# Seeding of the block inverse one pipeline step earlier, and the PI to PIF copy moved from GpSimd to ScalarE

A Trainium2 kernel in raw Bass, reviewed for correctness before it was run.

## The reference

~~~python
import numpy as np
import jax
import jax.numpy as jnp
def _softmax(x, axis=-1):
    return jax.nn.softmax(x, axis=axis)
def _gelu(x):
    return jax.nn.gelu(x, approximate=True)
def _silu(x):
    return jax.nn.silu(x)
def _sigmoid(x):
    return jax.nn.sigmoid(x)
def _layernorm(x, axis=-1, eps=1e-05):
    m = jnp.mean(x, axis=axis, keepdims=True)
    v = jnp.var(x, axis=axis, keepdims=True)
    return (x - m) / jnp.sqrt(v + eps)
def _scatter_add(tgt, idx, src, axis=0):
    return tgt.at[idx].add(src)
def _segment_sum(src, seg, n):
    return jax.ops.segment_sum(src, seg, n)
kernel_name = 'mk_recurrent_d1_jaxref_r4_32c6dc'
def setup_inputs(seed: int=0):
    np.random.seed(seed)
    _w = jnp.asarray
    def _L0_attn_setup():
        import jax, jax.numpy as jnp
        import numpy as np
        H, D = (8, 128)
        HID = 256
        K = 4
        EPS_QK = 1e-06
        EPS_NORM = 1e-05
        def short_conv(x, w):
            k = w.shape[-1]
            xp = jnp.pad(x, ((0, 0), (k - 1, 0), (0, 0)))
            xc = jnp.transpose(xp, (0, 2, 1))
            y = jax.lax.conv_general_dilated(xc, w, window_strides=(1,), padding='VALID', feature_group_count=w.shape[0])
            return jax.nn.silu(jnp.transpose(y, (0, 2, 1)))
        def _rmsn(t, eps):
            return t * jax.lax.rsqrt(jnp.mean(t * t, axis=-1, keepdims=True) + eps)
        key = jax.random.key(seed)
        ks = jax.random.split(key, 16)
        s = 0.02
        inp = {'x': jax.random.normal(ks[0], (2, 256, HID), dtype=jnp.float32), 'Wq': jax.random.normal(ks[1], (H * D, HID), dtype=jnp.float32) * s, 'Wk': jax.random.normal(ks[2], (H * D, HID), dtype=jnp.float32) * s, 'Wv': jax.random.normal(ks[3], (H * D, HID), dtype=jnp.float32) * s, 'wq_conv': jax.random.normal(ks[4], (H * D, 1, K), dtype=jnp.float32) * 0.3, 'wk_conv': jax.random.normal(ks[5], (H * D, 1, K), dtype=jnp.float32) * 0.3, 'wv_conv': jax.random.normal(ks[6], (H * D, 1, K), dtype=jnp.float32) * 0.3, 'Wfa': jax.random.normal(ks[7], (D, HID), dtype=jnp.float32) * s, 'Wfb': jax.random.normal(ks[8], (H * D, D), dtype=jnp.float32) * s, 'Wb': jax.random.normal(ks[9], (H, HID), dtype=jnp.float32) * s, 'Wga': jax.random.normal(ks[10], (D, HID), dtype=jnp.float32) * s, 'Wgb': jax.random.normal(ks[11], (H * D, D), dtype=jnp.float32) * s, 'A_log': jnp.log(jax.random.uniform(ks[12], (H,), minval=1.0, maxval=16.0, dtype=jnp.float32)), 'dt_bias': jnp.zeros((H, D), dtype=jnp.float32), 'o_norm_w': jnp.ones((D,), dtype=jnp.float32), 'Wo': jax.random.normal(ks[13], (HID, H * D), dtype=jnp.float32) * s}
        return inp
    _L0_attn_in = _L0_attn_setup()
    def _L0_ffn_setup():
        import math
        import jax, jax.numpy as jnp
        import numpy as np
        CAPACITY_FACTOR = 1.25
        key = jax.random.key(seed)
        ks = jax.random.split(key, 5)
        B, S, H, F, E = (4, 1024, 256, 256, 32)
        scale_in = 1.0 / math.sqrt(H)
        scale_mid = 1.0 / math.sqrt(F)
        return {'x': jax.random.normal(ks[0], (B, S, H), dtype=jnp.float32), 'w_router': jax.random.normal(ks[1], (H, E), dtype=jnp.float32) * scale_in, 'w_gate': jax.random.normal(ks[2], (E, H, F), dtype=jnp.float32) * scale_in, 'w_up': jax.random.normal(ks[3], (E, H, F), dtype=jnp.float32) * scale_in, 'w_down': jax.random.normal(ks[4], (E, F, H), dtype=jnp.float32) * scale_mid}
    _L0_ffn_in = _L0_ffn_setup()
    _d = {'L0_attn_x': _L0_attn_in['x'], 'L0_attn_Wq': _L0_attn_in['Wq'], 'L0_attn_Wk': _L0_attn_in['Wk'], 'L0_attn_Wv': _L0_attn_in['Wv'], 'L0_attn_wq_conv': _L0_attn_in['wq_conv'], 'L0_attn_wk_conv': _L0_attn_in['wk_conv'], 'L0_attn_wv_conv': _L0_attn_in['wv_conv'], 'L0_attn_Wfa': _L0_attn_in['Wfa'], 'L0_attn_Wfb': _L0_attn_in['Wfb'], 'L0_attn_Wb': _L0_attn_in['Wb'], 'L0_attn_Wga': _L0_attn_in['Wga'], 'L0_attn_Wgb': _L0_attn_in['Wgb'], 'L0_attn_A_log': _L0_attn_in['A_log'], 'L0_attn_dt_bias': _L0_attn_in['dt_bias'], 'L0_attn_o_norm_w': _L0_attn_in['o_norm_w'], 'L0_attn_Wo': _L0_attn_in['Wo'], 'L0_ffn_w_router': _L0_ffn_in['w_router'], 'L0_ffn_w_gate': _L0_ffn_in['w_gate'], 'L0_ffn_w_up': _L0_ffn_in['w_up'], 'L0_ffn_w_down': _L0_ffn_in['w_down']}
    _x0 = _d['L0_attn_x']
    _d['L0_attn_x'] = jax.random.normal(jax.random.fold_in(jax.random.key(seed), 1), (8, 512, 256), dtype=_x0.dtype)
    del _x0
    return _d
def reference(L0_attn_x, L0_attn_Wq, L0_attn_Wk, L0_attn_Wv, L0_attn_wq_conv, L0_attn_wk_conv, L0_attn_wv_conv, L0_attn_Wfa, L0_attn_Wfb, L0_attn_Wb, L0_attn_Wga, L0_attn_Wgb, L0_attn_A_log, L0_attn_dt_bias, L0_attn_o_norm_w, L0_attn_Wo, L0_ffn_w_router, L0_ffn_w_gate, L0_ffn_w_up, L0_ffn_w_down):
    def _L0_attn_ref(x, Wq, Wk, Wv, wq_conv, wk_conv, wv_conv, Wfa, Wfb, Wb, Wga, Wgb, A_log, dt_bias, o_norm_w, Wo):
        import jax, jax.numpy as jnp
        import numpy as np
        H, D = (8, 128)
        HID = 256
        K = 4
        EPS_QK = 1e-06
        EPS_NORM = 1e-05
        def short_conv(x, w):
            k = w.shape[-1]
            xp = jnp.pad(x, ((0, 0), (k - 1, 0), (0, 0)))
            xc = jnp.transpose(xp, (0, 2, 1))
            y = jax.lax.conv_general_dilated(xc, w, window_strides=(1,), padding='VALID', feature_group_count=w.shape[0])
            return jax.nn.silu(jnp.transpose(y, (0, 2, 1)))
        def _rmsn(t, eps):
            return t * jax.lax.rsqrt(jnp.mean(t * t, axis=-1, keepdims=True) + eps)
        B, T, _ = x.shape
        scale = float(D) ** (-0.5)
        q = short_conv(x @ Wq.T, wq_conv).reshape(B, T, H, D)
        k = short_conv(x @ Wk.T, wk_conv).reshape(B, T, H, D)
        v = short_conv(x @ Wv.T, wv_conv).reshape(B, T, H, D)
        q = scale ** 2 * _rmsn(q, EPS_QK)
        k = scale * _rmsn(k, EPS_QK)
        a_logits = (x @ Wfa.T @ Wfb.T).reshape(B, T, H, D)
        g = -jnp.exp(A_log)[None, None, :, None] * jax.nn.softplus(a_logits + dt_bias)
        beta = jax.nn.sigmoid(x @ Wb.T)
        def step(S, inputs):
            q_t, k_t, v_t, g_t, b_t = inputs
            S = S * jnp.exp(g_t)[..., None]
            kv = jnp.einsum('bhd,bhdv->bhv', k_t, S)
            delta = b_t[..., None] * (v_t - kv)
            S = S + k_t[..., None] * delta[:, :, None, :]
            o = jnp.einsum('bhd,bhdv->bhv', q_t, S)
            return (S, o)
        tb = lambda t: jnp.moveaxis(t, 1, 0)
        S0 = jnp.zeros((B, H, D, D), dtype=x.dtype)
        _, o_t = jax.lax.scan(step, S0, (tb(q), tb(k), tb(v), tb(g), tb(beta)))
        out = jnp.moveaxis(o_t, 0, 1)
        gate = (x @ Wga.T @ Wgb.T).reshape(B, T, H, D)
        out = _rmsn(out, EPS_NORM) * o_norm_w * jax.nn.sigmoid(gate)
        return out.reshape(B, T, H * D) @ Wo.T
    def _L0_ffn_ref(x, w_router, w_gate, w_up, w_down):
        import math
        import jax, jax.numpy as jnp
        import numpy as np
        CAPACITY_FACTOR = 1.25
        B, S, H = x.shape
        E = w_gate.shape[0]
        T = B * S
        C = int(math.ceil(CAPACITY_FACTOR * T / E))
        xt = x.reshape(T, H)
        logits = xt @ w_router
        probs = jax.nn.softmax(logits, axis=-1)
        top1 = jnp.argmax(probs, axis=-1)
        gate = jnp.take_along_axis(probs, top1[:, None], axis=1)[:, 0]
        onehot = jax.nn.one_hot(top1, E, dtype=jnp.int32)
        pos = jnp.cumsum(onehot, axis=0)[jnp.arange(T), top1] - 1
        accepted = pos < C
        slot = jnp.where(accepted, top1 * C + pos, E * C)
        buf = jnp.zeros((E * C + 1, H), dtype=x.dtype).at[slot].set(xt)
        buf = buf[:E * C].reshape(E, C, H)
        g = jnp.einsum('ech,ehf->ecf', buf, w_gate)
        u = jnp.einsum('ech,ehf->ecf', buf, w_up)
        y = jnp.einsum('ecf,efh->ech', jax.nn.silu(g) * u, w_down)
        out_tok = y.reshape(E * C, H)[jnp.clip(slot, 0, E * C - 1)]
        out_tok = jnp.where(accepted[:, None], out_tok * gate[:, None], 0.0)
        return (xt + out_tok).reshape(B, S, H)
    x = L0_attn_x
    xn = _layernorm(x, axis=-1)
    s = _L0_attn_ref(xn, L0_attn_Wq, L0_attn_Wk, L0_attn_Wv, L0_attn_wq_conv, L0_attn_wk_conv, L0_attn_wv_conv, L0_attn_Wfa, L0_attn_Wfb, L0_attn_Wb, L0_attn_Wga, L0_attn_Wgb, L0_attn_A_log, L0_attn_dt_bias, L0_attn_o_norm_w, L0_attn_Wo)
    g = _silu(_L0_ffn_ref(xn, L0_ffn_w_router, L0_ffn_w_gate, L0_ffn_w_up, L0_ffn_w_down))
    x = x + s * g
    return x
_drawn_inputs = setup_inputs
def setup_inputs(seed=0):
    import zlib
    import numpy as np
    out = dict(_drawn_inputs(seed))
    spreads = {'L0_attn_dt_bias': (0.0, 0.8), 'L0_attn_o_norm_w': (1.0, 0.6)}
    factors = {'L0_attn_Wfa': 8.0,
     'L0_attn_Wfb': 8.0,
     'L0_attn_Wb': 8.0,
     'L0_attn_Wga': 8.0,
     'L0_attn_Wgb': 8.0,
     'L0_attn_A_log': 8.0,
     'L0_ffn_w_router': 8.0,
     'L0_ffn_w_gate': 8.0,
     'L0_ffn_w_up': 8.0,
     'L0_ffn_w_down': 8.0}
    for name, (base, spread) in spreads.items():
        noise = np.random.default_rng([zlib.crc32(name.encode()), seed]).standard_normal(out[name].shape)
        drawn = base * np.exp(spread * noise) if base else spread * noise
        out[name] = jnp.asarray(drawn.astype(out[name].dtype))
    for name, factor in factors.items():
        out[name] = (out[name] * factor).astype(out[name].dtype)
    return out
~~~

## The kernel before

This version passed the check below.

Parts that the change does not touch are left out, as marked.

~~~python
import concourse.bass as bass
from concourse import mybir
from contextlib import ExitStack
F32 = mybir.dt.float32
I32 = mybir.dt.int32
U32 = mybir.dt.uint32
ALU = mybir.AluOpType
ACT = mybir.ActivationFunctionType
AX = mybir.AxisListType
B, T, HID = 8, 512, 256
H, D, TAPS = 8, 128, 4
E, F = 32, 256
TOK = B * T
P = 128
KH = HID // P
NC = T // P
NT = TOK // P
SEQS = B * H
CAP = -(-TOK * 5 // (4 * E))
SLOTS = E * CAP
CAPB = CAP - P
HALF = P // 2
Q = 32
NB = P // Q
EPS_QK, EPS_NORM, EPS_LN = 1e-6, 1e-5, 1e-5
Q_EPS = EPS_NORM * float(D) ** 2
W_Q, W_K, W_V, W_F, W_G = 0, KH * D, 2 * KH * D, 3 * KH * D, 3 * KH * D + D
W_CONV = W_G + D
W_DT = W_CONV + 3 * TAPS
W_A = W_DT + 1
W_COLS = W_A + 1
O_COLS = HID + 1
C_ID = 0
C_TRI = C_ID + P
C_ONE = C_TRI + P
C_ID32 = C_ONE + P
C_LOW = C_ID32 + Q
C_REV = C_LOW + 5 * Q
C_TOK = C_REV + E
C_COLS = C_TOK + NT
M_DIAG = 0
M_LEV = P
M_COLS = M_LEV + 5 * HALF
# ... lines 44 to 66 left out
class Signal:
    def __init__(self, ctx, nc, name, per):
        self.sem = ctx.enter_context(nc.semaphore(name))
        self.per = per
    def at(self, n, k):
        return n * self.per + k
def stand(eng, passed):
    eng.sem_inc(passed, 1)
def hold(eng, signal, n, k):
# ... lines 76 to 79 left out
def build(nc, x, wpack, wopack, wsmall, wgate, wup, wdown, cst, msk, out, slots, ys):
    ctx = ExitStack()
    with ctx:
        def sb(name, shape, dt=F32):
            return ctx.enter_context(nc.sbuf_tensor(name, shape, dt))
        def bank(name):
            return ctx.enter_context(nc.psum_tensor(name, [P, 512], F32))
        def sig(name, per=1):
            return Signal(ctx, nc, name, per)
        C = sb("C", [P, C_COLS])
        M = sb("M", [P, M_COLS], I32)
        XN = sb("XN", [P, NT, HID])
        XT = sb("XT", [P, KH, TOK])
        ACC = sb("ACC", [P, NT, HID])
        FG = sb("FG", [P, 2, TOK])
        FA, GA = FG[:, 0, :], FG[:, 1, :]
        BETA = sb("BETA", [P, H, NT])
        ident = C[:, C_ID:C_ID + P]
        W = sb("W", [P, W_COLS])
        WO = sb("WO", [P, O_COLS])
        WOS = sb("WOS", [P, HID])
        NEGA = sb("NEGA", [P, 1])
        EXA = sb("EXA", [P, 1])
        Y = sb("Y", [P, 3, T])
        RAW = [sb(f"RAW{p}", [P, 2, T]) for p in range(2)]
        SQ = Y[:, 0:2, :]
        GABS = sb("GABS", [P, T])
        GREL = sb("GREL", [P, T])
        GU = sb("GU", [P, T])
        GL = sb("GL", [P, T])
        DEC = GL
        VR = GU
        KQ = [sb(f"KQ{p}", [P, 2, T]) for p in range(2)]
        MQ = [sb(f"MQ{p}", [P, NC, 2, P]) for p in range(2)]
        K5 = sb("K5", [P, NC, P])
        K6 = sb("K6", [HALF, NC, HALF])
        VS = [sb(f"VS{p}", [P, NC, P]) for p in range(2)]
        KST = sb("KST", [P, NC, P])
        SG = [sb(f"SG{p}", [P, T]) for p in range(2)]
        AT = [sb(f"AT{p}", [P, NC]) for p in range(2)]
        ZK = sb("ZK", [P, 2 * NC])
        ZQ = [sb(f"ZQ{p}", [P, NC]) for p in range(2)]
        CV = [sb(f"CV{p}", [P, NC]) for p in range(2)]
        RC = sb("RC", [P, NC])
        RI = sb("RI", [P, NC])
        EXPO = sb("EXPO", [P, 2 * NC])
        BI = sb("BI", [P, NC, Q])
        BT = sb("BT", [P, NC, Q])
        UU = sb("UU", [P, NC, Q])
        U5 = sb("U5", [P, NC, P])
        BU = sb("BU", [P, NC, HALF])
        B64 = BU[0:HALF, :, :]
        U6 = BU[HALF:P, :, :]
        PI = sb("PI", [P, NC, P])
        PIF = sb("PIF", [P, NC, P])
        ST = [sb(f"ST{p}", [P, P]) for p in range(2)]
        RV = sb("RV", [P, P])
        DL = sb("DL", [P, P])
        FY = sb("FY", [P, NC])
        FR = sb("FR", [P, NC])
        WS = sb("WS", [P, KH, 2 * P + E + H])
        XS = [t[:, 0:2, :].rearrange("p a (b d) -> p (a b) d", d=HID) for t in (KQ[0], RAW[1])]
        XC = [t[:, 0:2, :].rearrange("p a (b d) -> p (a b) d", d=HID) for t in (KQ[1], Y)]
        BST = sb("BST", [P, NC, 6])
        MV = sb("MV", [P, NC, 2])
        VE = sb("VE", [P, NC])
        RS = sb("RS", [P, NC])
        RL = VR[0:E + H, :]
        LG = RAW[0][:, :, :].rearrange("p a (b e) -> p (a b) e", e=E)
        R1 = KQ[0][:, :, :].rearrange("p a (b e) -> p (a b) e", e=E)
        R2 = Y[:, 0:2, :].rearrange("p a (b e) -> p (a b) e", e=E)
        ROW = sb("ROW", [P, 10, NT])
        GATE_ROW = 9
        flat_row = ROW[:, :, :].rearrange("p r t -> p (r t)")
        OSQ, GT = flat_row[:, 0:P], flat_row[:, P:2 * P]
        TOT = WS[:, :, :].rearrange("p k w -> p (k w)")[:, 0:T - NC * 2]
        SCI = sb("SCI", [P, NT], U32)
        GAI = sb("GAI", [P, NT], U32)
        PJ = [bank("PJ0"), bank("PJ1")]
        PL = [bank("PL0"), bank("PL1")]
        PR, PO, PV, PM = bank("PR"), bank("PO"), bank("PV"), bank("PM")
# ... lines 161 to 266 left out
        EW = [fg_flat[:, k * 1536:(k + 1) * 1536].rearrange("p (w k f) -> p w k f", w=3, k=KH) for k in range(4)]
        EX = [xt_flat[:, k * 512:(k + 1) * 512].rearrange("p (a d) -> p a d", a=2) for k in range(4)]
        def pair(at, width):
            return [xt_flat[:, at + p * width:at + (p + 1) * width] for p in range(2)]
        EXT = [t.rearrange("p (k c) -> p k c", k=KH) for t in pair(2048, KH * CAP)]
        EH = [t.rearrange("p (k c) -> p k c", k=KH) for t in pair(2048 + 2 * KH * CAP, KH * CAP)]
        ES = [t.rearrange("p (k c) -> p k c", k=KH) for t in pair(2048 + 4 * KH * CAP, KH * CAP)]
        EY = [t.rearrange("p (a d) -> p a d", a=2) for t in pair(2048 + 6 * KH * CAP, 2 * HID)]
        TB, GUB, YB = (PM, PV), ((PJ[0], PJ[1]), (PR, PO)), PL
        YG = FG[:, :, :].rearrange("p a (t d) -> p (a t) d", d=HID)
        FX = [RAW[0], KQ[0]]
        FX = [t[:, :, :].rearrange("p a (b d) -> p (a b) d", d=HID) for t in FX]
        FO = [t[:, 0:2, :].rearrange("p a (b d) -> p (a b) d", d=HID) for t in (KQ[1], Y)]
# ... lines 280 to 335 left out
        def _(pe):
# ... lines 337 to 381 left out
            def step(na, ni, nr, p):
# ... lines 383 to 442 left out
                def inverse_v(l):
# ... lines 444 to 447 left out
                    for c in range(NC):
                        last = mm(PV[:, c * Q:(c + 1) * Q], MQ[p][:, c, 0, :], BI[:, c, :], start=True, stop=True)
                    last.then_inc(vmm.sem, 1)
                def inverse_w(l):
                    hold(pe, umask, ni, l + 1)
                    hold(pe, btr, ni, l + 1)
                    for c in range(NC):
                        last = mm(PV[:, P + c * Q:P + (c + 1) * Q], PI[:, c, :], UU[:, c, :], start=True, stop=True)
                    last.then_inc(wmm.sem, 1)
                def neighbours_v():
                    hold(pe, bnew, ni, 6)
                    hold(pe, up5, ni, 4)
                    for c in range(NC):
                        last = mm(PV[:, c * Q:(c + 1) * Q], K5[:, c, :], BI[:, c, :], start=True, stop=True)
                    last.then_inc(vmm.sem, 1)
                def neighbours_w():
                    hold(pe, btr, ni, 6)
                    hold(pe, u5e, ni, 2)
                    for c in range(NC):
                        last = mm(PV[:, P + c * Q:P + (c + 1) * Q], U5[:, c, :], BT[:, c, :], start=True, stop=True)
                    last.then_inc(wmm.sem, 1)
                def halves_v():
                    hold(pe, b64, ni, 3)
# ... lines 471 to 473 left out
                    for c in range(NC):
                        last = mm(PV[HALF:P, c * HALF:(c + 1) * HALF], K6[:, c, :], B64[:, c, :], start=True, stop=True)
                    last.then_inc(vmm.sem, 1)
                def halves_w():
                    hold(pe, u6, ni, 1)
                    stand(pe, passed["pe"])
                    for c in range(NC):
                        last = mm(PV[0:HALF, 256 + c * HALF:256 + (c + 1) * HALF], U6[:, c, :],
                                  PIF[HALF:P, c, HALF:P], start=True, stop=True)
                    last.then_inc(wmm.sem, 1)
                def transpose_k():
                    hold(pe, ks, ni, 7)
# ... lines 486 to 496 left out
                def delta(c):
# ... lines 498 to 501 left out
                    else:
                        hold(pe, rv, nr, c)
                        rhs = RV[:, :]
                    mm(PR[:, P:2 * P], PIF[:, c, :], rhs, start=True, stop=True).then_inc(dmm.sem, 1)
                def state_out(c):
                    hold(pe, dl, nr, c + 1)
# ... lines 508 to 599 left out
        def _(act):
            A = nc.scalar.activation
            def copy_x(b, p):
                act.wait_ge(s_xc.sem, (b + 1) * NC)
                A(XN[:, bass.ds(b * NC, NC), :], XC[p], ACT.Copy).then_inc(s_xn.sem, 1)
            def transform(b, p, i):
                act.wait_ge(s_tr.sem, b + 1)
                A(XT[:, 1, bass.ds(b * T, T)], PJ[1][:, :], ACT.Copy).then_inc(s_xt1.sem, 1)
                act.wait_ge(s_rl.sem, b + 1)
                A(RL[:, :], PR[0:E + H, :], ACT.Copy).then_inc(s_rls.sem, 1)
                act.wait_ge(s_fa.sem, b + 1)
                A(FA[:, bass.ds(b * T, T)], PL[0][:, :], ACT.Copy).then_inc(s_far.sem, 1)
                if not (isinstance(b, int) and b == B - 1):
                    copy_x(b + 1, 1 - p)
# ... lines 614 to 621 left out
            def step(na, ni, nr, p):
# ... lines 623 to 625 left out
                def tap_zero(j):
                    hold(act, proj, na, j + 2)
                    if j == 0:
                        hold(act, ssum, na, 0)
                    A(Y[:, j, :], PJ[(j + 1) % 2][:, :], ACT.Copy,
                      scale=W[:, W_CONV + j * TAPS + TAPS - 1:W_CONV + j * TAPS + TAPS]).then_inc(tap.sem, 1)
                def deltas(c):
                    hold(act, dmm, nr, c + 1)
                    hold(act, omm, nr, c)
                    A(DL[:, :], PR[:, P:2 * P], ACT.Copy).then_inc(dl.sem, 1)
                def out_squares(c):
                    hold(act, omm, nr, c + 1)
                    hold(act, oss, nr, c)
                    A(OSQ, PM[:, 0:P], ACT.Square).then_inc(osq.sem, 1)
                def upper5():
                    hold(act, lev, ni, 7)
                    hold(act, mask, ni, 6)
                    hold(act, vmm, ni, -1)
                    for g in range(2):
                        lo = g * HALF
                        src = PL[1][lo:lo + Q, :].rearrange("p (c k i) -> p c k i", c=NC, k=2)
                        A(K5[lo:lo + Q, :, lo + Q:lo + 2 * Q], src[:, :, 0, g * Q:(g + 1) * Q], ACT.Copy
                          ).then_inc(up5.sem, 1)
                        A(MQ[p][lo:lo + Q, :, 1, lo + Q:lo + 2 * Q], src[:, :, 1, g * Q:(g + 1) * Q], ACT.Copy
                          ).then_inc(up5.sem, 1)
                def upper6():
                    hold(act, lev, ni, 8)
                    src = PL[0][0:HALF, :].rearrange("p (c k i) -> p c k i", c=NC, k=2)
                    A(K6[:, :, :], src[:, :, 0, :], ACT.Copy).then_inc(up6.sem, 1)
                    A(MQ[p][0:HALF, :, 1, HALF:P], src[:, :, 1, :], ACT.Copy).then_inc(up6.sem, 1)
                if a_:
                    act.preload_act_table_set("natural_log_exp_and_others")
# ... lines 658 to 683 left out
                    A(DEC[:, :], GREL[:, :], ACT.Exp, scale=NEGA[:, 0:1]).then_inc(dec.sem, 1)
                    hold(act, conv, na, 6)
                    hold(act, ktr, na, -1)
                    A(RAW[q][:, :, :], Y[:, 0:2, :], ACT.Silu).then_inc(silu.sem, 1)
                if r_: deltas(2)
                if r_: out_squares(2)
                if a_:
                    hold(act, silu, na, 1)
                    A(SQ, RAW[q][:, :, :], ACT.Square).then_inc(sq.sem, 1)
                    hold(act, conv, na, 9)
                    A(VR[:, :], Y[:, 2, :], ACT.Silu).then_inc(silu.sem, 1)
                if i_: upper5()
                if i_:
                    upper6()
                if r_: deltas(3)
                if r_: out_squares(3)
                if a_:
                    hold(act, vtr, na, 1)
                    hold(act, rinv, na, 1)
                    hold(act, dmm, na, -NC)
                    for c in range(NC):
                        A(VS[q][:, c, :], PJ[1][:, c * P:(c + 1) * P], ACT.Copy, scale=RI[:, c:c + 1]).then_inc(vsc.sem, 1)
                if a_:
                    hold(act, proj, na, 5)
                    hold(act, gt, na, -NC)
                    A(SG[q][:, :], PJ[0][:, :], ACT.Tanh, scale=0.5).then_inc(gate.sem, 1)
                if i_:
                    hold(act, ktr, ni, 1)
                    hold(act, smm, ni, 0)
                    A(KST[:, :, :].rearrange("p c d -> p (c d)"), PM[:, :], ACT.Copy).then_inc(kst.sem, 1)
            act.wait_ge(s_zero.sem, 1)
            act.wait_ge(s_idx.sem, 1)
            steps(act, step)
            def outputs(e, k, half):
                p = k % 2
                hold(act, e_yo[p], half, 0)
                act.wait_ge(e_ym.sem, e_ym.at(e, 1))
                A(EY[p][:, 0, :], YB[p][:, 0:HID], ACT.Copy).then_inc(e_y.sem, 1)
                A(EY[p][0:CAPB, 1, :], YB[p][0:CAPB, HID:2 * HID], ACT.Copy).then_inc(e_y.sem, 1)
                act.wait_ge(e_y.sem, e_y.at(e, 2))
                act.dma_start(ys[bass.ds(e * CAP, P), :], EY[p][:, 0, :]).then_inc(e_yo[p].sem, 16)
# ... lines 725 to 745 left out
            with act.Fori(1, B // 2) as i:
                final(i, 0, False)
                final(i, 1, False)
            for p in range(2):
                act.wait_ge(f_o[p].sem, f_o[p].at(B // 2, 0))
        @block.vector
        def _(dve):
            V = nc.vector
            V.memset(ACC[:, :, :], 0.0)
            for t in (MQ[0], MQ[1], K5, U5, PI):
                V.memset(t[:], 0.0)
            V.memset(B64, 0.0)
# ... lines 758 to 760 left out
            def statistics(b, p, i):
# ... lines 762 to 764 left out
                for c in range(NC):
                    dve.wait_ge(s_stats.sem, b * NC + c + 1)
                    stand(dve, passed["dve"])
                    V.bn_aggr(MV[:, c, :], BST[:, c, :]).then_inc(s_aggr.sem, 1)
                dve.wait_ge(s_aggr.sem, (b + 1) * NC)
                V.tensor_scalar(VE[:, :], MV[:, :, 1], EPS_LN, None, ALU.add).then_inc(s_var.sem, 1)
            def normalise(b, p):
# ... lines 772 to 774 left out
                for c in range(NC):
                    V.tensor_scalar(XC[p][:, c, :], XS[p][:, c, :], MV[:, c, 0:1], RS[:, c:c + 1], ALU.subtract, ALU.mult
                                    ).then_inc(s_xc.sem, 1)
            def transform(b, p, i):
# ... lines 779 to 796 left out
            dve.wait_ge(s_bt.sem, B)
            V.tensor_scalar(BETA[:, :, :], BETA[:, :, :], 0.5, 0.5, ALU.mult, ALU.add).then_inc(s_beta.sem, 1)
            dve.wait_ge(s_lg.sem, B)
            mx, km, se, pos, ok, slot, scat, gath, tmp, gt_ = (ROW[:, i, :] for i in range(GATE_ROW + 1))
            def over_e(row):
                return row.unsqueeze(2).broadcast_to([P, NT, E])
            link(V.tensor_reduce(mx, LG[:, :, :], AX.X, ALU.max))
            link(V.tensor_tensor(R1[:, :, :], LG[:, :, :], over_e(mx), ALU.is_equal))
            link(V.tensor_tensor(R1[:, :, :], R1[:, :, :],
                                 C[:, C_REV:C_REV + E].unsqueeze(1).broadcast_to([P, NT, E]), ALU.mult))
            link(V.tensor_reduce(km, R1[:, :, :], AX.X, ALU.max))
            V.tensor_tensor(R2[:, :, :], R1[:, :, :], over_e(km), ALU.is_equal).then_inc(s_oh.sem, 1)
# ... lines 809 to 816 left out
            for i in range(2):
                link(V.tensor_tensor(R1[:, i * hb:(i + 1) * hb, :].rearrange("p t e -> p (t e)"),
                                     R1[:, i * hb:(i + 1) * hb, :].rearrange("p t e -> p (t e)"), PL[i][:, :], ALU.add))
            link(V.tensor_tensor(R1[:, :, :], R1[:, :, :], R2[:, :, :], ALU.mult))
            link(V.tensor_reduce(pos, R1[:, :, :], AX.X, ALU.add))
            link(V.tensor_scalar(ok, pos, float(CAP), None, ALU.is_le))
            link(V.tensor_scalar(tmp, km, -float(CAP), float(SLOTS) - 1.0, ALU.mult, ALU.add))
            link(V.tensor_tensor(slot, tmp, pos, ALU.add))
            link(V.tensor_tensor(scat, slot, C[:, C_TOK:C_TOK + NT], ALU.subtract))
            link(V.tensor_tensor(scat, scat, ok, ALU.mult))
            link(V.tensor_tensor(scat, scat, C[:, C_TOK:C_TOK + NT], ALU.add))
            link(V.tensor_copy(SCI[:, :], scat))
# ... lines 829 to 831 left out
            link(V.tensor_reduce(se, LG[:, :, :], AX.X, ALU.add))
            link(V.reciprocal(gt_, se))
            V.tensor_tensor(gt_, gt_, ok, ALU.mult).then_inc(s_idx.sem, 1)
            def step(na, ni, nr, p):
                a_, i_, r_ = na is not None, ni is not None, nr is not None
                q = 1 - p
                def convolve(j):
                    src = PJ[(j + 1) % 2]
                    hold(dve, tap, na, j + 1)
                    for i, lag in enumerate((1, 2, 3)):
                        if i:
                            hold(dve, conv, na, 3 * j + i)
                        w = W_CONV + j * TAPS + TAPS - 1 - lag
                        V.scalar_tensor_tensor(Y[:, j, lag:T], src[:, 0:T - lag], W[:, w:w + 1], Y[:, j, lag:T],
                                               ALU.mult, ALU.add).then_inc(conv.sem, 1)
                def transpose_small(l, into_bt):
                    hold(dve, bnew, ni, l + 2)
                    for g in range(NB):
                        rows = slice(g * Q, (g + 1) * Q)
                        last = V.transpose(PI[rows, :, rows], BI[rows, :, :])
                    if into_bt:
                        last = V.transpose(BT[:, :, :].rearrange("p c q -> p (c q)"),
                                           BI[:, :, :].rearrange("p c q -> p (c q)"))
                    last.then_inc(btr.sem, 1)
                def inverse_first():
                    hold(dve, zk, ni, 3)
                    hold(dve, vmm, ni, -1)
                    V.tensor_tensor(BI[:, :, :], C[:, C_ID32:C_ID32 + Q].unsqueeze(1).broadcast_to([P, NC, Q]),
                                    CV[p][:, :].unsqueeze(2).broadcast_to([P, NC, Q]), ALU.mult).then_inc(bnew.sem, 1)
                    hold(dve, wmm, ni, -1)
                    hold(dve, pif, ni, 0)
                    transpose_small(-1, False)
                def inverse_u(l):
                    hold(dve, vmm, ni, l + 1)
                    low = C[:, C_LOW + l * Q:C_LOW + (l + 1) * Q].unsqueeze(1).broadcast_to([P, NC, Q])
                    V.tensor_tensor(UU[:, :, :], PV[:, 0:P].rearrange("p (c q) -> p c q", c=NC), low, ALU.mult
                                    ).then_inc(umask.sem, 1)
                def inverse_b(l):
                    hold(dve, wmm, ni, l + 1)
                    V.tensor_tensor(BI[:, :, :], BI[:, :, :], PV[:, P:2 * P].rearrange("p (c q) -> p c q", c=NC),
                                    ALU.subtract).then_inc(bnew.sem, 1)
                    transpose_small(l, l == 4)
                def merge(l):
                    s = 1 << l
                    hold(dve, lev, ni, l + 2)
                    if l:
                        hold(dve, tot, ni, l)
                    hold(dve, kq, ni, l + 1)
                    nb = T // (2 * s)
                    left = totals(l, p).rearrange("p (b u) -> p b u", u=2)[:, :, 0]
                    for a in range(2):
                        right = halves(KQ[p][:, a, :], l, 1)
                        i = V.tensor_tensor(right, right, left.unsqueeze(2).broadcast_to([P, nb, s]), ALU.mult)
                    i.then_inc(kq.sem, 1)
                def keep(l):
                    hold(dve, lev, ni, l + 2)
                    if l < 0:
                        hold(dve, omm, ni, -NC)
                        stand(dve, passed["dve"])
                        V.copy_predicated(MQ[p][:, :, 1, :],
                                          M[:, M_DIAG:M_DIAG + P].unsqueeze(1).broadcast_to([P, NC, P]),
                                          PL[1][:, :].rearrange("p (c i) -> p c i", c=NC)).then_inc(mask.sem, 1)
                        return
# ... lines 895 to 897 left out
                    hold(dve, mask, ni, l + 1)
                    stand(dve, passed["dve"])
                    V.copy_predicated(halves(MQ[p][:, :, :, :].rearrange("p c k i -> p (c k) i"), l, 1),
                                      m.unsqueeze(1).broadcast_to([P, 2 * NC, nb, s]),
                                      PL[l % 2][:, :].rearrange("p (a b s) -> p a b s", a=2 * NC, s=s)
                                      ).then_inc(mask.sem, 1)
                def next_state(c):
# ... lines 905 to 907 left out
                    else:
                        hold(dve, st, nr, c)
                        hold(dve, omm, nr, c)
                        V.scalar_tensor_tensor(ST[(c + 1) % 2][:, :], ST[c % 2][:, :], AT[q][:, c:c + 1],
                                               PR[:, 2 * P:3 * P], ALU.mult, ALU.add).then_inc(st.sem, 1)
                def right_side(c):
                    hold(dve, r1, nr, c)
                    hold(dve, dmm, nr, c)
                    V.tensor_tensor(RV[:, :], VS[q][:, c, :], PR[:, 0:P], ALU.subtract).then_inc(rv.sem, 1)
                def gated(c):
                    hold(dve, omm, nr, c + 1)
                    hold(dve, osq, nr, c + 1)
                    hold(dve, outm, nr, c)
                    V.scalar_tensor_tensor(GT, SG[q][:, c * P:(c + 1) * P], 1.0, PM[:, 0:P], ALU.add, ALU.mult
                                           ).then_inc(gt.sem, 1)
                def out_square(c):
                    hold(dve, outm, nr, c + 1)
                    V.tensor_scalar(FY[:, c:c + 1], PO[:, 128 + c:129 + c], ZQ[q][:, c:c + 1], 1.0 / D,
                                    ALU.add, ALU.mult).then_inc(fy.sem, 1)
                def accumulate(c):
                    hold(dve, outm, nr, c + 1)
                    hold(dve, fr, nr, c + 1)
                    dst = ACC[:, bass.ds(batch(nr) * NC + c, 1), :].rearrange("p a d -> p (a d)")
                    V.scalar_tensor_tensor(dst, PO[:, 256:512], FR[:, c:c + 1], dst, ALU.mult, ALU.add
                                           ).then_inc(acc.sem, 1)
                if i_: inverse_first()
                if a_:
                    hold(dve, nega, na, 1)
                    V.tensor_scalar(NEGA[:, :], EXA[:, :], -1.0, None, ALU.mult).then_inc(nega.sem, 1)
                if i_: merge(0); keep(-1); keep(0)
                if r_:
                    hold(dve, wo_ready, head(nr), 16)
                    hold(dve, outm, nr, 0)
                    V.tensor_scalar(WOS[:, :], WO[:, 0:HID], WO[:, HID:HID + 1], 0.5, ALU.mult, ALU.mult
                                    ).then_inc(wos.sem, 1)
                if i_: merge(1); inverse_u(0); keep(1)
                if a_:
                    hold(dve, gu, na, 1)
                    V.tensor_scalar(GABS[:, :], GU[:, :], 1.0, -1.0, ALU.add, ALU.add).then_inc(gr.sem, 1)
                if i_: inverse_b(0)
                if r_: next_state(0); gated(0)
                if i_: merge(2)
                if r_: right_side(1)
# ... lines 951 to 957 left out
                if i_: inverse_b(2)
                if r_: accumulate(0); next_state(1); gated(1)
                if i_: merge(4)
                if r_: right_side(2)
# ... lines 962 to 966 left out
                if i_: inverse_u(4)
                if r_: next_state(2); accumulate(1)
                if i_: inverse_b(4)
                if r_: gated(2)
                if i_: merge(6)
                if r_: right_side(3)
                if i_:
                    hold(dve, vmm, ni, 6)
                    for g in range(2):
                        lo = g * HALF
# ... lines 977 to 981 left out
                if a_:
                    hold(dve, ssum, na, 2)
                    hold(dve, rinv, na, 0)
                    V.tensor_scalar(ZK[:, :], PO[:, 136:136 + 2 * NC], D * EPS_QK, None, ALU.add).then_inc(zk.sem, 1)
                    hold(dve, zk, na, 1)
                    V.reciprocal(RC[:, :], ZK[:, 0:NC]).then_inc(zk.sem, 1)
                    hold(dve, zk, na, 2)
                    V.tensor_tensor(CV[q][:, :], RC[:, :],
                                    BETA[:, :, :].rearrange("p h t -> p (h t)")[:, bass.ds(na * NC, NC)], ALU.mult
                                    ).then_inc(zk.sem, 1)
                if i_:
                    hold(dve, wmm, ni, 6)
                    hold(dve, pif, ni, 1)
                    for g in range(2):
                        lo = g * HALF
                        V.tensor_scalar(PIF[lo:lo + Q, :, lo + Q:lo + 2 * Q],
                                        PV[lo:lo + Q, P:2 * P].rearrange("p (c q) -> p c q", c=NC), -1.0, None, ALU.mult
                                        ).then_inc(p5.sem, 1)
                    hold(dve, p5, ni, 1)
                    V.transpose(B64[Q:2 * Q, :, 0:Q], PIF[0:Q, :, Q:2 * Q]).then_inc(b64.sem, 1)
                if r_: out_square(2)
                if i_:
                    hold(dve, vmm, ni, 7)
                    V.tensor_copy(U6, PV[HALF:P, 0:256].rearrange("p (c q) -> p c q", c=NC)).then_inc(u6.sem, 1)
                if r_: gated(3)
                if a_:
                    hold(dve, silu, na, 1)
                    hold(dve, dec, na, 1)
                    hold(dve, omm, na, -NC)
                    V.tensor_tensor(KQ[q][:, :, :], RAW[q][:, :, :],
                                    DEC[:, :].unsqueeze(1).broadcast_to([P, 2, T]), ALU.mult).then_inc(kq.sem, 1)
                if r_: accumulate(2)
                if i_:
                    hold(dve, wmm, ni, 7)
                    V.tensor_scalar(PIF[0:HALF, :, HALF:P], PV[0:HALF, 256:512].rearrange("p (c q) -> p c q", c=NC),
                                    -1.0, None, ALU.mult).then_inc(p6.sem, 1)
                if r_: out_square(3)
                if a_:
                    hold(dve, fy, na, -NC)
                    V.tensor_scalar(ZQ[q][:, :], ZK[:, NC:2 * NC], Q_EPS, None, ALU.mult).then_inc(zq.sem, 1)
                if r_: accumulate(3)
            steps(dve, step)
            def slot_tokens(e, k):
                dve.wait_ge(e_tr.sem, e_tr.at(e, 1))
                hold(dve, e_gu, e, -2)
                V.tensor_copy(EXT[k % 2][:, :, :].rearrange("p k c -> p (k c)"), TB[k % 2][:, 0:KH * CAP]
                              ).then_inc(e_xt.sem, 1)
            def expert(e, k, i):
                p = k % 2
                if not (isinstance(e, int) and e == E - 1):
                    slot_tokens(e + 1, (k + 1) % 4)
                dve.wait_ge(e_gu.sem, e_gu.at(e, 2))
                dve.wait_ge(e_s.sem, e_s.at(e, 1))
                hold(dve, e_ym, e, -1)
                V.tensor_tensor(EH[p][:, :, :].rearrange("p k c -> p (k c)"),
                                ES[p][:, :, :].rearrange("p k c -> p (k c)"), GUB[p][1][:, 0:KH * CAP], ALU.mult
                                ).then_inc(e_h.sem, 1)
            slot_tokens(0, 0)
            experts(dve, expert)
            def last(b):
                p = b % 2
                dve.wait_ge(f_s.sem, f_s.at(b, 1))
                V.tensor_tensor(FO[p], FO[p], ACC[:, b * NC:(b + 1) * NC, :], ALU.mult).then_inc(f_v.sem, 1)
                dve.wait_ge(f_x[p].sem, f_x[p].at(b // 2, 16))
                dve.wait_ge(f_v.sem, f_v.at(b, 1))
                V.tensor_tensor(FO[p], FO[p], FX[p], ALU.add).then_inc(f_v.sem, 1)
            for b in range(B):
                dve.wait_ge(f_g[b].sem, 16 * NC)
                for t in range(b * NC, (b + 1) * NC):
                    i = V.scalar_tensor_tensor(XN[:, t, :], YG[:, t, :], gt_[:, t:t + 1], XN[:, t, :], ALU.mult, ALU.add)
                i.then_inc(f_p.sem, 1)
                if b:
# ... lines 1054 to 1056 left out
        def _(pool):
            G = nc.gpsimd
            pool.wait_ge(s_zero.sem, 1)
            def rstd(b, p, i):
                pool.wait_ge(s_var.sem, b + 1)
                hold(pool, s_xc, b * NC, 0)
                G.tensor_tensor(RS[:, :], VE[:, :], EXPO[:, NC:2 * NC], ALU.pow).then_inc(s_rstd.sem, 1)
            batches(pool, rstd)
            def scatter(quarter):
                if quarter == 0:
                    pool.wait_ge(s_idx.sem, 1)
                    pool.wait_ge(s_xn.sem, B)
                    pool.wait_ge(s_zd.sem, 32)
                for t in range(quarter * NT // 4, (quarter + 1) * NT // 4):
                    G.indirect_dma_start(slots[:, :], bass.IndirectOffsetOnAxis(SCI[:, t:t + 1], 0), XN[:, t, :], None
                                         ).then_inc(s_sc.sem, 16)
            def step(na, ni, nr, p):
                a_, i_, r_ = na is not None, ni is not None, nr is not None
                def suffix(l):
                    s = 1 << l
                    hold(pool, lev, ni, l + 2)
                    if l:
                        hold(pool, tot, ni, l)
                        hold(pool, ks, ni, l)
                    if l < 2:
                        hold(pool, kq, ni, 1)
                    pair = totals(l, p).rearrange("p (b u) -> p b u", u=2)
                    left = halves(RAW[p][:, 0, :], l, 0)
                    G.tensor_tensor(left, left, pair[:, :, 1].unsqueeze(2).broadcast_to([P, T // (2 * s), s]), ALU.mult
                                    ).then_inc(ks.sem, 1)
                    if l == 0:
                        hold(pool, kq, ni, 0)
                    if l == 6:
                        hold(pool, st, ni, -(NC - 1))
                    G.tensor_tensor(totals(l + 1, p), pair[:, :, 0], pair[:, :, 1], ALU.mult).then_inc(tot.sem, 1)
                def out_norm(c):
                    hold(pool, fy, nr, c + 1)
                    hold(pool, acc, nr, 0)
                    G.tensor_tensor(FR[:, c:c + 1], FY[:, c:c + 1], EXPO[:, NC:NC + 1], ALU.pow).then_inc(fr.sem, 1)
                if i_: suffix(0)
                if a_:
                    hold(pool, gr, na, 1)
                    G.tensor_tensor(GABS[:, :], GU[:, :], GABS[:, :], ALU.subtract).then_inc(gp.sem, 1)
                if i_: suffix(1)
                if a_:
                    hold(pool, gl, na, 1)
                    G.tensor_tensor(GREL[:, :], GREL[:, :], GL[:, :], ALU.add).then_inc(gp.sem, 1)
                if i_: suffix(2)
                if a_:
                    hold(pool, gp, na, 2)
                    G.tensor_tensor(GREL[:, :], GREL[:, :], GABS[:, :], ALU.add).then_inc(gp.sem, 1)
                if r_: out_norm(0)
                if i_: suffix(3); suffix(4)
                if r_: out_norm(1)
                if i_: suffix(5); suffix(6)
                if i_:
                    hold(pool, btr, ni, 6)
                    hold(pool, dmm, ni, 0)
                    stand(pool, passed["pool"])
                    G.tensor_copy(PIF[:, :, :], PI[:, :, :]).then_inc(pif.sem, 1)
                if a_:
                    hold(pool, zk, na, 1)
                    hold(pool, vsc, na, 0)
                    G.tensor_tensor(RI[:, :], ZK[:, 0:NC], EXPO[:, 0:NC], ALU.pow).then_inc(rinv.sem, 1)
                if r_: out_norm(2); out_norm(3)
                if a_ and isinstance(na, int):
                    scatter(na)
            steps(pool, step)
            for p in range(2):
                pool.wait_ge(e_yo[p].sem, e_yo[p].at(E // 2, 0))
            for t in range(NT):
                G.indirect_dma_start(YG[:, t, :], None, ys[:, :],
                                     bass.IndirectOffsetOnAxis(GAI[:, t:t + 1], 0)).then_inc(f_g[t // NC].sem, 16)
def kernel(L0_attn_x, L0_attn_Wq, L0_attn_Wk, L0_attn_Wv, L0_attn_wq_conv, L0_attn_wk_conv, L0_attn_wv_conv,
           L0_attn_Wfa, L0_attn_Wfb, L0_attn_Wb, L0_attn_Wga, L0_attn_Wgb, L0_attn_A_log, L0_attn_dt_bias,
# ... lines 1132 to 1162 left out
    }
    nc = bacc.Bacc("TRN2", target_bir_lowering=False, num_devices=1)
    aps = [nc.dram_tensor(n, v.shape, mybir.dt.from_np(v.dtype), kind="ExternalInput").ap() for n, v in arrays.items()]
    out = nc.dram_tensor("out_dram", (TOK, HID), F32, kind="ExternalOutput").ap()
    slots = nc.dram_tensor("slots_dram", (SLOTS + TOK, HID), F32, kind="Internal").ap()
    ys = nc.dram_tensor("expert_out_dram", (SLOTS, HID), F32, kind="Internal").ap()
# ... lines 1169 to 1172 left out
~~~

## The change

The change shortens the critical path at the head of each pipeline step. The seed of the triangular inverse (`inverse_first`) now runs at the tail of the step that produced its `CV`, so the next step's inverse can start at once. The copy of `PI` into `PIF` moves from GpSimd to ScalarE, right after `deltas(3)`, which frees the Pool queue for the `RI` and `out_norm` work. `accumulate(2)` is pulled ahead of the large `KQ` multiply so that the last output projection is released sooner.

~~~diff
--- before.py
+++ after.py
@@ -695,8 +695,12 @@
                 if i_: upper5()
                 if i_:
                     upper6()
                 if r_: deltas(3)
+                if i_:
+                    hold(act, btr, ni, 6)
+                    hold(act, dmm, ni, 0)
+                    A(PIF[:, :, :], PI[:, :, :], ACT.Copy).then_inc(pif.sem, 1)
                 if r_: out_squares(3)
                 if a_:
                     hold(act, vtr, na, 1)
                     hold(act, rinv, na, 1)
@@ -843,25 +847,25 @@
                             hold(dve, conv, na, 3 * j + i)
                         w = W_CONV + j * TAPS + TAPS - 1 - lag
                         V.scalar_tensor_tensor(Y[:, j, lag:T], src[:, 0:T - lag], W[:, w:w + 1], Y[:, j, lag:T],
                                                ALU.mult, ALU.add).then_inc(conv.sem, 1)
-                def transpose_small(l, into_bt):
-                    hold(dve, bnew, ni, l + 2)
+                def transpose_small(n, l, into_bt):
+                    hold(dve, bnew, n, l + 2)
                     for g in range(NB):
                         rows = slice(g * Q, (g + 1) * Q)
                         last = V.transpose(PI[rows, :, rows], BI[rows, :, :])
                     if into_bt:
                         last = V.transpose(BT[:, :, :].rearrange("p c q -> p (c q)"),
                                            BI[:, :, :].rearrange("p c q -> p (c q)"))
                     last.then_inc(btr.sem, 1)
                 def inverse_first():
-                    hold(dve, zk, ni, 3)
-                    hold(dve, vmm, ni, -1)
+                    hold(dve, zk, na, 3)
+                    hold(dve, vmm, na, -1)
                     V.tensor_tensor(BI[:, :, :], C[:, C_ID32:C_ID32 + Q].unsqueeze(1).broadcast_to([P, NC, Q]),
-                                    CV[p][:, :].unsqueeze(2).broadcast_to([P, NC, Q]), ALU.mult).then_inc(bnew.sem, 1)
-                    hold(dve, wmm, ni, -1)
-                    hold(dve, pif, ni, 0)
-                    transpose_small(-1, False)
+                                    CV[q][:, :].unsqueeze(2).broadcast_to([P, NC, Q]), ALU.mult).then_inc(bnew.sem, 1)
+                    hold(dve, wmm, na, -1)
+                    hold(dve, pif, na, 0)
+                    transpose_small(na, -1, False)
                 def inverse_u(l):
                     hold(dve, vmm, ni, l + 1)
                     low = C[:, C_LOW + l * Q:C_LOW + (l + 1) * Q].unsqueeze(1).broadcast_to([P, NC, Q])
                     V.tensor_tensor(UU[:, :, :], PV[:, 0:P].rearrange("p (c q) -> p c q", c=NC), low, ALU.mult
@@ -869,9 +873,9 @@
                 def inverse_b(l):
                     hold(dve, wmm, ni, l + 1)
                     V.tensor_tensor(BI[:, :, :], BI[:, :, :], PV[:, P:2 * P].rearrange("p (c q) -> p c q", c=NC),
                                     ALU.subtract).then_inc(bnew.sem, 1)
-                    transpose_small(l, l == 4)
+                    transpose_small(ni, l, l == 4)
                 def merge(l):
                     s = 1 << l
                     hold(dve, lev, ni, l + 2)
                     if l:
@@ -929,9 +933,8 @@
                     hold(dve, fr, nr, c + 1)
                     dst = ACC[:, bass.ds(batch(nr) * NC + c, 1), :].rearrange("p a d -> p (a d)")
                     V.scalar_tensor_tensor(dst, PO[:, 256:512], FR[:, c:c + 1], dst, ALU.mult, ALU.add
                                            ).then_inc(acc.sem, 1)
-                if i_: inverse_first()
                 if a_:
                     hold(dve, nega, na, 1)
                     V.tensor_scalar(NEGA[:, :], EXA[:, :], -1.0, None, ALU.mult).then_inc(nega.sem, 1)
                 if i_: merge(0); keep(-1); keep(0)
@@ -1002,24 +1005,24 @@
                 if r_: out_square(2)
                 if i_:
                     hold(dve, vmm, ni, 7)
                     V.tensor_copy(U6, PV[HALF:P, 0:256].rearrange("p (c q) -> p c q", c=NC)).then_inc(u6.sem, 1)
-                if r_: gated(3)
+                if r_: gated(3); accumulate(2)
                 if a_:
                     hold(dve, silu, na, 1)
                     hold(dve, dec, na, 1)
                     hold(dve, omm, na, -NC)
                     V.tensor_tensor(KQ[q][:, :, :], RAW[q][:, :, :],
                                     DEC[:, :].unsqueeze(1).broadcast_to([P, 2, T]), ALU.mult).then_inc(kq.sem, 1)
-                if r_: accumulate(2)
                 if i_:
                     hold(dve, wmm, ni, 7)
                     V.tensor_scalar(PIF[0:HALF, :, HALF:P], PV[0:HALF, 256:512].rearrange("p (c q) -> p c q", c=NC),
                                     -1.0, None, ALU.mult).then_inc(p6.sem, 1)
                 if r_: out_square(3)
                 if a_:
                     hold(dve, fy, na, -NC)
                     V.tensor_scalar(ZQ[q][:, :], ZK[:, NC:2 * NC], Q_EPS, None, ALU.mult).then_inc(zq.sem, 1)
+                    inverse_first()
                 if r_: accumulate(3)
             steps(dve, step)
             def slot_tokens(e, k):
                 dve.wait_ge(e_tr.sem, e_tr.at(e, 1))
@@ -1108,13 +1111,8 @@
                 if r_: out_norm(0)
                 if i_: suffix(3); suffix(4)
                 if r_: out_norm(1)
                 if i_: suffix(5); suffix(6)
-                if i_:
-                    hold(pool, btr, ni, 6)
-                    hold(pool, dmm, ni, 0)
-                    stand(pool, passed["pool"])
-                    G.tensor_copy(PIF[:, :, :], PI[:, :, :]).then_inc(pif.sem, 1)
                 if a_:
                     hold(pool, zk, na, 1)
                     hold(pool, vsc, na, 0)
                     G.tensor_tensor(RI[:, :], ZK[:, 0:NC], EXPO[:, 0:NC], ALU.pow).then_inc(rinv.sem, 1)
~~~

## The check

The check is the build for the chip, then a run in the instruction-level simulator with its race detector on. The run must end, and the outputs must be finite and agree with the reference within bounds. The ways it can end:

A. it passes
B. a data race: two accesses to the same memory (SBUF, PSUM or DRAM) that nothing orders, a PSUM bank conflict among them
C. a semaphore race: a wait that different increments can meet, or an increment or clear that is not ordered with a wait and can change what the wait sees
D. deadlock or hang: instructions wait on each other for ever, whether the build finds the cycle, the simulator stops, or the run times out
E. NaN or inf turns up in an output or on the way
F. wrong values: finite, but they differ from the reference by more than the check allows
G. a read of memory that was never written or still holds another tile's data, or an access out of bounds
H. the build refuses the kernel: no space, an operand or instruction that the hardware rules do not allow, or a check of the builder such as low-precision accumulation
I. the chip stops the program with an error

## The review, before the run

The stage offsets come first. `VS[q]` is written for `na` and read for `nr`, and `AT[p]` is written for `ni` and read as `AT[q]` for `nr`. So ni = na-1, nr = na-2, and `p` alternates.

**Seed inputs.** `CV[q]` in step na is the buffer that the next step called `CV[p]`, so the index swap is right. `hold(dve, zk, na, 3)` covers its write.

**BI reuse.** `vmm` counts 7 per sequence: five `inverse_v`, `neighbours_v` and `halves_v`. `hold(dve, vmm, na, -1)` is 7·ni+6, which is `neighbours_v`, the last visible PE reader of `BI`. DVE has already waited for `vmm, ni, 7` before `U6`, and that also covers any `B64` fill from `BI`.

**PI reuse.** `inverse_w` is the visible PE reader, and `hold(dve, wmm, na, -1)` is 7·ni+6. The copy reader is covered by `hold(dve, pif, na, 0)`, which means copies 0..ni are finished. All three waits are already satisfied in program order when `i_` holds, so they cannot block. For na=0 the targets are -1, -1 and 0, as they were for ni=0 before.

**Counts.** `bnew` and `btr` stay at 6 per sequence. In step na, `inverse_b(0..4)` for ni brings `bnew` to 6·na, then the seed makes it 6·na+1. `transpose_small(na, -1, False)` waits for exactly that. ACT's `hold(act, btr, ni, 6)` is 6·na. Each sequence is seeded once under `a_`, and the drain steps seed nothing. `pif` still gets one increment per sequence, now from ACT alone.

**PIF on ACT.** Delta matmuls of nr are the old readers. `hold(act, dmm, ni, 0)` is 4·ni, the value `deltas(3)` just waited for. Older `halves_w` reads and `p5`/`p6` writes precede `btr` 6 through DVE order. New `p5` writes still follow `hold(dve, pif, ni, 1)`. A ScalarE fp32 Copy from SBUF to SBUF keeps the values, and Copy sits in every table set (the Trainium skill, "ScalarE: Activation LUTs"). The dropped `stand` only incremented `passed["pool"]`, on which no shown code waits. Other ACT instructions follow two or three holds without one.

**Deadlock.** `pif` now sits behind ACT's earlier work: the silu of `VR` (`conv` 9), `upper5`, `upper6` and `deltas(3)`.
- DVE's stretch after the `pif` wait is fully visible and contains no `convolve`, `merge`, `keep` or `right_side`. Every DVE input ACT needs is therefore issued earlier.
- `inverse_b(4)`, which gives `btr` 6, also precedes `right_side(3)`.
- `halves_v` already needed the `K6` that `upper6` fills, so lev 8 precedes it on PE.
- `out_squares(3)` feeds only `gated(3)` and later work.
- `accumulate(2)` needs `outm` 3, already waited for in `gated(3)`, and `fr` 3. Pool produces `fr` 3 after `out_square(2)`, and Pool no longer waits for `btr`.

**Lost implied order (least trusted).** `bnew` 1 used to imply that `accumulate(3)` had finished reading `PO`, and now it does not.
- A next-step PE write into `PO` could collide with that read, since the hazard is per bank and quadrant (the Trainium skill, "PSUM — Partial Sum Buffer").
- `outm` for c=0 needs `gt`, which DVE produces after `accumulate(3)`. `ssum` needs `sq`, hence `conv` from the next step.
- The `oss` matmul for c=0 needs its order after `accumulate(3)` from some wait in the omitted PE code, such as an `acc` hold. In the old order `gated(3)` ran before `accumulate(2)`, so c=3 already needed such a hold. A per-`c` hold covers c=0 as well.

**PV bank.** The `U6` and `p6` reads still precede the seed, so an early `inverse_v(0)` cannot meet them.

**KQ and Pool.** `kq` still precedes `p6` and `bnew`; only `acc` 3 stops implying it, and the visible readers hold `kq`. `RI` keeps `zk` and `vsc`, and `out_norm` keeps `fy` and `acc`.

**Initialisation.** `PI` is zeroed at the start, and `PIF` is fully written by each copy.

Chances: A 86%, B 6%, C 1%, D 3%, E 0.5%, F 2%, G 0.5%, H 0.5%, I 0.5%.

Forecast: A

## The result

The version passed the check.

## Which parts matter

Each of these was run through the same check:

- the change without its part at lines 699 to 699 (from `if r_: out_squares(3)`) of the kernel before: deadlocked ("DeadlockException: Deadlock detected! / simulate(): machine quiescent with 11 timeline(s) still parked — deadlock: /   core 0 I-113: parked on SemWait { wait: SyncWait { sync_type: semaphore, id: 135, ant_name: Some("proj"), wait_mode: sem_ge_reg, wait_value: None, wait_reg: Some("SP_tmp_110") }, receive_overhead_ns: 0 }")
- the change without its part at lines 1022 to 1116 (from `if r_: accumulate(3)`) of the kernel before: deadlocked ("DeadlockException: Deadlock detected! / simulate(): machine quiescent with 7 timeline(s) still parked — deadlock: /   core 0 I-113: parked on SemWait { wait: SyncWait { sync_type: semaphore, id: 135, ant_name: Some("proj"), wait_mode: sem_ge_reg, wait_value: None, wait_reg: Some("SP_tmp_110") }, receive_overhead_ns: 0 }")

## Why

The version passed the check, race detector included. The reasons below are read from the code. The two runs with a part left out decide only what they removed.

**The `pif` count.** The Pool copy is gone, so `A(PIF[:, :, :], PI[:, :, :], ACT.Copy).then_inc(pif.sem, 1)` is the only increment of `pif` in the shown code. The run without line 699's part had no shown producer and deadlocked. In DVE order `hold(dve, pif, ni, 1)` stands before the `p5` writes. For ni=0 its target is 1, and the count stays 0. PE's `halves_w` waits for `u6` 1, and the shown `u6` increment comes after that `pif` wait, so PE stops there at the latest. That fits the one waiter printed, a wait on `proj`. The tool text does not print DVE's own wait.

**The seed.** The run without lines 1022 to 1116 left out the `inverse_first()` call and kept the Pool copy beside the ACT one. The call at the head of the step was already deleted, so nothing seeded `BI`. The first `btr` of a sequence comes only from `transpose_small(na, -1, False)`. PE's `inverse_w(0)` waits with `hold(pe, btr, ni, l + 1)` for count 1. The next producer of `btr` is `inverse_b(0)`, which in DVE order first waits for `wmm` 1, the increment of that same `inverse_w(0)`. This cycle exists at the latest there. PE may stop sooner, at a hold in the omitted lines. This run does not isolate the effect of two `pif` increments per sequence.

**The index swap.** In step na the seed reads `CV[q]`, the buffer the following step would have called `CV[p]`. `hold(dve, zk, na, 3)` orders its write before the read. `transpose_small` now takes `n`, so the seed waits for `bnew` 6·na+1 and the later calls keep `ni`. Two slips would have broken this (not run). `CV[p]` would seed with the wrong sequence. `ni` in the seed's transpose would, in a step that has an `ni`, make its `bnew` wait already true, leaving the `BI` write and the transposes unordered by a semaphore.

**Reuse of `BI`, `PI` and `PV`.** The waits `vmm`, `wmm` at (na, -1) equal 7·ni+6, past `neighbours_v` and `neighbours_w`. `hold(dve, pif, na, 0)` lets the copy finish before `PI` is rewritten. The `U6` and `p6` reads of `PV` precede the seed in DVE order. A seed placed before `p6` would let the next sequence's `bnew` come before that read (not run).

**`PIF` on ACT.** `hold(act, btr, ni, 6)` puts the copy after the last transposes. `hold(act, dmm, ni, 0)` is 4·ni, so all four deltas of the older sequence have finished reading `PIF`. DVE issues `inverse_b(4)`, the source of `btr` 6, before `right_side(3)` and before its own `pif` wait. No shown DVE work that ACT's earlier instructions need stands after that `pif` wait, so ACT's new place after `deltas(3)` closes no cycle that the shown lines reveal.

**`PO`.** The seed now increments `bnew` before `accumulate(3)` reads `PO`. What keeps PE off `PO` for the next sequence's first output lies in omitted PE lines. The pass says the order suffices in the simulator. It does not show which wait provides it.

## On a chip

The page "PSUM — Partial Sum Buffer" says that two engines on one bank and quadrant at once raise an error and can lose data, so on a chip the `PO` and `PV` orders must come from waits, not from timing; no chip run is shown. No run shown measured whether the earlier seed and the ACT copy make a step faster; on that, nothing is shown.

## The review in hindsight

The review forecast A and was right. The deciding steps were the counts and the deadlock trace: `pif` "still gets one increment per sequence, now from ACT alone", and "Each sequence is seeded once under `a_`". The two runs with a part left out removed that single producer and that single seed, and both deadlocked, as those counts imply.

The trace of ACT's new queue position was also sound. It placed `inverse_b(4)` before `right_side(3)` and found that every DVE input ACT needs is issued before DVE's `pif` wait.

The `PO` paragraph is thinner. That PE needs some wait on `accumulate(2)` for c=3 follows from the old order, where `gated(3)` preceded `accumulate(2)`; that it is an `acc` hold is not shown. "A per-`c` hold covers c=0 as well" assumes the form of that hold, which lies in omitted code. The review marked this place as least trusted, and the pass agrees with it without showing the line.

## What to carry to other kernels

When a producer moves to another engine, count the semaphore's increments per trip again and check that they still equal what its waits expect, with the old producer gone and the new one present; in the run with none, the printed waiter was parked on another semaphore, `proj`. When work moves across a pipeline step, re-index every wait and every alternating buffer in it, and pass the stage index to shared helpers that are now called for two stages. List what the moved increment used to imply about older reads, PSUM bank reads above all, and find the wait that now carries each one.
